# A change to a kernel

A Trainium2 kernel in raw Bass. Each change is traced through the code before it is run; then its result is given, and at the end why.

## The inputs

From the reference program:

~~~python
kernel_name = 'mk_conv_seq_d2_conv_nchw128_r4_f4dc82'
~~~

The reference program's inputs, by name, type and shape:

~~~text
x: float32 [32, 32, 16, 16]
L0_conv_ln1_w: float32 [32]
L0_conv_ln2_w: float32 [32]
L0_conv_dw_w: float32 [16, 1, 3, 3]
L0_conv_dw_b: float32 [16]
L0_conv_qkvl_w: float32 [32, 16, 1, 1]
L0_conv_qkvl_b: float32 [32]
L0_conv_fc1_w: float32 [128, 32, 1, 1]
L0_conv_fc1_b: float32 [128]
L0_conv_pos_w: float32 [128, 1, 3, 3]
L0_conv_pos_b: float32 [128]
L0_conv_fc2_w: float32 [32, 128, 1, 1]
L0_conv_fc2_b: float32 [32]
L1_conv_Wq: float32 [32, 32]
L1_conv_bq: float32 [32]
L1_conv_Wk: float32 [32, 32]
L1_conv_bk: float32 [32]
L1_conv_Wv: float32 [32, 32]
L1_conv_bv: float32 [32]
~~~

## The kernel

This version passes the check below. Parts that the changes do not touch are left out, as marked.

~~~python
from contextlib import ExitStack
import concourse.bass as bass
from concourse import mybir
ALU = mybir.AluOpType
ACT = mybir.ActivationFunctionType
F32 = mybir.dt.float32
AX_X = mybir.AxisListType.X
P = 128
C = 32
G = P // C
B = 32
SIDE = 16
NPIX = SIDE * SIDE
HALVES = 2
SLOTS = B // G
CHUNKS = SLOTS // 2
BANK = 512
C2, C4 = C // 2, C // 4
HID = 128
ROW = SIDE + 1
ROWS = SIDE + 2
IMAGE = ROWS * ROW
INNER = ROW + 1
CLASSES = 4
POOLED = NPIX // 4
QK = 2 * G * C4
LN_EPS = 1e-5
PROBS = 4
TAPS = [(dy, dx) for dy in (-1, 0, 1) for dx in (-1, 0, 1)]
CENTRE = 4
TAP_ORDER = [4, 0, 1, 2, 3, 5, 6, 7, 8]
LOW = (0, 1, 2, 3)
HIGH = (4, 5, 6, 7)
ON_DVE = 0
ON_PE = (1, 2, 3)
PIXEL_ORDER = (1, 2, 0, 3)
UNIT_ROWS = 2 * SIDE + 2
UNIT_STEPS = 2 * 9
def columns(sizes):
    at, out = 0, {}
    for name, n in sizes:
        out[name] = (at, at + n)
        at += n
    return out, at
FIRST_COLS, FIRST_N = columns([("centre", C), ("mean", C), ("ln1_w", 1), ("ln2_w", 1)])
SECOND_COLS, SECOND_N = columns([
    ("qk_w", QK), ("qk_keep", 1), ("qk_one", 1), ("attn_taps", 9 * C), ("attn_b", 1),
    ("pool", CLASSES * P), ("keep", C),
])
THIRD_COLS, THIRD_N = columns([
    ("fc1_w", HID), ("fc1_b", 1), ("taps", 9 * C), ("unit_taps", 9), ("pos_b", G), ("fc2_w", C), ("fc2_rot", G * C),
    ("fc2_b", 1), ("wq", C), ("wk", C), ("wv", P), ("bq", 1), ("bk", 1), ("bv", P),
])
def quadrant(q):
    return slice(C * q, C * (q + 1))
def rotated(g, t):
    return (g + t) % G
def build(nc, x_in, first_in, second_in, third_in, out):
    with ExitStack() as ctx:
        def sb(name, shape):
            return ctx.enter_context(nc.sbuf_tensor(name, shape, F32))
        def sem(name):
            return ctx.enter_context(nc.semaphore(name))
        ps = ctx.enter_context(nc.psum_tensor("ps", [P, 8, BANK], F32))
# ... lines 65 to 68 left out
        eps_col = sb("eps_col", [P, 1])
        npad = sb("npad", [P, (SLOTS + 1) * IMAGE])
        hpad = sb("hpad", [P, (SLOTS * G + 1) * IMAGE])
        parity = sb("parity", [P, CHUNKS, CLASSES * P])
        swapped = sb("swapped", [P, CHUNKS, BANK])
        rstd = sb("rstd", [P, CHUNKS, BANK])
        qk_tok = sb("qk_tok", [P, HALVES, 2 * CLASSES * QK])
        kf = sb("kf", [P, HALVES * 2, G * C])
        qf = sb("qf", [P, HALVES * 2, G * C4])
        att = sb("att", [P, HALVES, G * C4])
        att_max = sb("att_max", [P, HALVES, G])
        att_sum = sb("att_sum", [P, HALVES, G])
        att_inv = sb("att_inv", [P, HALVES, G])
        att_blocks = sb("att_blocks", [P, HALVES, G * C])
        att_turned = sb("att_turned", [P, HALVES, G * C])
        mix_w = sb("mix_w", [P, SLOTS, C])
        res1 = sb("res1", [P, CHUNKS, BANK])
        m = sb("m", [P, CHUNKS, BANK])
        acc = sb("acc", [P, 2 * G, BANK])
        unit = sb("unit", [P, G, 2 * ROWS * SIDE])
        X = sb("X", [P, CHUNKS, BANK])
        v_tok = sb("v_tok", [P, SLOTS, 2 * P])
        prob = sb("prob", [P, PROBS * G, 2 * NPIX])
        smax = sb("smax", [P, SLOTS, 2 * G])
        row_sum = sb("row_sum", [P, SLOTS, 2 * G])
        row_inv = sb("row_inv", [P, SLOTS, 2 * G])
        def c1(name):
            return first[:, FIRST_COLS[name][0]:FIRST_COLS[name][1]]
        def c2(name):
            return second[:, SECOND_COLS[name][0]:SECOND_COLS[name][1]]
        def c3(name):
            return third[:, THIRD_COLS[name][0]:THIRD_COLS[name][1]]
        def slot(buf, s):
            return buf[:, s // 2, (s % 2) * NPIX:(s % 2 + 1) * NPIX]
        def slots(ap):
            return ap.rearrange("p (t n) -> p t n", n=NPIX)
        def in_rows(ap):
            return ap.rearrange("p (y s) -> p y s", s=SIDE)
        def padded(buf, first, n, tap):
            dy, dx = TAPS[tap]
            off = first * IMAGE + INNER + dy * ROW + dx
            return buf[:, off:off + n * IMAGE].rearrange("p (i y s) -> p i y s", i=n, s=ROW)[:, :, 0:SIDE, 0:SIDE]
        def inside(images, tap):
            dy, dx = TAPS[tap]
            return images[:, :, max(0, -dy):SIDE - max(0, dy), max(0, -dx):SIDE - max(0, dx)]
        def pixels(ap):
            return ap.rearrange("p (i y s) -> p i y s", y=SIDE, s=SIDE)
        def h_first(k, g):
            return (G * k + g) * 2
        def two(banks):
            lo, hi = banks
            return ps[:, lo:hi + 1:hi - lo, :]
        def pair(banks, k):
            return two(banks[2 * (k % 2):2 * (k % 2) + 2])[:, :, 0:NPIX]
        def acc_buf(k, g):
            return acc[:, G * (ON_PE.index(k) % 2) + g, :]
        def unit_buf(lo, hi):
            return unit[:, lo:hi, :].rearrange("p u (t n) -> p u t n", t=2)[:, :, :, 0:NPIX]
        def turn_of(k):
            return PIXEL_ORDER.index(k)
        def x_count(s):
            return {1: 1 + s % 2, 2: 3 + s % 2, 0: 5, 3: 6 + s % 2}[s // 2]
        def slot_of_qk(s):
            return {0: 1, 1: 2, 6: 3, 7: 4}[s]
        def slot_turn(s):
            return 2 * turn_of(s // 2) + s % 2
        x_loaded = [sem(f"x_loaded{k}") for k in range(CHUNKS)]
        first_loaded, second_loaded, third_loaded = sem("first_loaded"), sem("second_loaded"), sem("third_loaded")
        eps_set, kf_zeroed, blocks_zeroed, mix_preset = (
            sem("eps_set"), sem("kf_zeroed"), sem("blocks_zeroed"), sem("mix_preset"))
        unit_border_zeroed = sem("unit_border_zeroed")
        centred, squared, var_ready, log_ready, rstd_ready, normed = (
            [sem(f"{name}{ln}") for ln in range(2)]
            for name in ("centred", "squared", "var_ready", "log_ready", "rstd_ready", "normed"))
        parity_split, qk_proj, qk_gelu, k_pooled, q_pooled, q_scaled = (
            sem("parity_split"), sem("qk_proj"), sem("qk_gelu"), sem("k_pooled"), sem("q_pooled"), sem("q_scaled"))
        att_scores, att_shifted, att_exp, mix_ready = (
            sem("att_scores"), sem("att_shifted"), sem("att_exp"), sem("mix_ready"))
        attn_conv, attn_gelu, mixed, res1_ready = (
            sem("attn_conv"), sem("attn_gelu"), sem("mixed"), sem("res1_ready"))
        fc1_done, hid_gelu, conv_done, conv_gelu, unit_step, unit_gelu, hidden_added, fc2_done, X_ready = (
            sem("fc1_done"), sem("hid_gelu"), sem("conv_done"), sem("conv_gelu"), sem("unit_step"), sem("unit_gelu"), sem("hidden_added"),
            sem("fc2_done"), sem("X_ready"))
        qk_of_pair, qk_of_slot, q_ready, k_ready, k_by_vector, v_proj, v_ready = (
            sem("qk_of_pair"), sem("qk_of_slot"), sem("q_ready"), sem("k_ready"), sem("k_by_vector"), sem("v_proj"), sem("v_ready"))
        scores_done, max_ready, exp_done, v_scaled, av_done, y_ready, stored = (
            sem("scores_done"), sem("max_ready"), sem("exp_done"), sem("v_scaled"), sem("av_done"),
            sem("y_ready"), sem("stored"))
        dve_chain, sums_inverted, last_v_scaled = sem("dve_chain"), sem("sums_inverted"), sem("last_v_scaled")
        block = ctx.enter_context(nc.Block())
        @block.sync
        def _(sp):
            def load(k):
                sp.dma_start(x[:, k, :], x_in[:, k * BANK:(k + 1) * BANK]).then_inc(x_loaded[k], 16)
            load(0)
            load(1)
            sp.dma_start(second[:, :], second_in).then_inc(second_loaded, 16)
            load(2)
            load(3)
            sp.dma_start(third[:, :], third_in).then_inc(third_loaded, 16)
            for k in PIXEL_ORDER[:-1]:
                sp.wait_ge(y_ready, 2 * turn_of(k) + 2)
                sp.dma_start(out[:, k * BANK:(k + 1) * BANK], m[:, k, :]).then_inc(stored, 16)
            for s in range(SLOTS - 2, SLOTS):
                sp.wait_ge(y_ready, s + 1)
                sp.dma_start(out[:, s * NPIX:(s + 1) * NPIX], slot(m, s)).then_inc(stored, 16)
            sp.wait_ge(stored, 16 * (CHUNKS + 1))
        @block.gpsimd
        def _(pool):
            pool.memset(eps_col[:, :], LN_EPS).then_inc(eps_set, 1)
            images = hpad[:, h_first(ON_DVE, 0) * IMAGE:(h_first(ON_DVE, G) + 1) * IMAGE]
            rows = images[:, 0:2 * G * IMAGE].rearrange("p (i y s) -> p i y s", i=2 * G, s=ROW)
            below = images[:, IMAGE - ROW:IMAGE - ROW + 2 * G * IMAGE].rearrange("p (i c) -> p i c", i=2 * G)
            pool.memset(images[:, 0:ROW], 0.0).then_inc(unit_border_zeroed, 1)
            pool.memset(below[:, :, 0:2 * ROW], 0.0).then_inc(unit_border_zeroed, 1)
            pool.memset(rows[:, :, 1:SIDE + 1, 0:1], 0.0).then_inc(unit_border_zeroed, 1)
            pool.memset(kf[:, :, :], 0.0).then_inc(kf_zeroed, 1)
            pool.memset(att_blocks[:, :, :], 0.0).then_inc(blocks_zeroed, 1)
            pool.wait_ge(second_loaded, 16)
            pool.tensor_copy(mix_w[:, :, :], c2("keep").unsqueeze(1).to_broadcast([P, SLOTS, C])
                             ).then_inc(mix_preset, 1)
            def scale_values(s):
                pool.wait_ge(sums_inverted, slot_turn(s) + 1)
                v = v_tok[:, s, :].rearrange("p (n c) -> p n c", c=C)
                pool.tensor_tensor(v, v, row_inv[:, s, :].unsqueeze(2).to_broadcast([P, 2 * G, C]), ALU.mult
                                   ).then_inc(v_scaled, 1)
            def add_hidden(g):
                pool.wait_ge(unit_gelu, g // 2 + 1)
                sums = unit[:, g, :].rearrange("p (t y s) -> p t y s", t=2, s=SIDE)[:, :, 0:SIDE, :]
                pool.tensor_tensor(sums, sums, padded(hpad, h_first(ON_DVE, g), 2, CENTRE), ALU.add
                                   ).then_inc(hidden_added, 1)
            scale_values(2)
# ... lines 201 to 206 left out
        def _(pe):
            def centre(ln, k, banks):
                for t in range(2):
                    s = 2 * k + t
                    for g in range(G):
                        last = pe.matmul(ps[quadrant(rotated(g, s)), banks[s % 4], 0:NPIX], c1("centre")[quadrant(g), :],
                                         slot((x, res1)[ln], s)[quadrant(g), :], start=True, stop=True)
                last.then_inc(centred[ln], 1)
            def variance(ln, k, banks):
                pe.wait_ge(squared[ln], k + 1)
                for t in range(2):
                    s = 2 * k + t
                    for g in range(G):
                        q = rotated(g, s)
                        last = pe.matmul(ps[quadrant(g), banks[s % 4], 0:NPIX], c1("mean")[quadrant(q), :],
                                         slot(swapped, s)[quadrant(q), :], start=True, stop=True)
                last.then_inc(var_ready[ln], 1)
            def qk(H, bank):
                for a in range(2):
                    k = 2 * H + a
                    pe.wait_ge(parity_split, CLASSES * (k + 1))
                    for cl in range(CLASSES):
                        at = (a * CLASSES + cl) * QK
                        last = pe.matmul(ps[:, bank, at:at + QK], parity[:, k, cl * P:(cl + 1) * P],
                                         c2("qk_w"), start=True, stop=True)
                last.then_inc(qk_proj, 1)
            def attn_conv_taps(H, lo, hi, banks, rows=range(G)):
                for i in range(lo, hi):
                    tap = TAP_ORDER[i]
                    for t in range(G):
                        s = G * H + t
                        for g in rows:
                            last = pe.matmul(inside(pixels(ps[quadrant(rotated(g, s)), banks[t], 0:NPIX]), tap),
                                             c2("attn_taps")[quadrant(g), tap * C:(tap + 1) * C],
                                             inside(padded(npad[quadrant(g), :], s, 1, tap), tap),
                                             start=i == 0, stop=i == 8)
                if hi == 9:
                    last.then_inc(attn_conv, 1)
            def pool_queries(H, bank):
                pe.wait_ge(qk_gelu, H + 1)
                q_cols = qk_tok[:, H, :].rearrange("p (a k w d) -> p a k w d", a=2, k=CLASSES, w=2)
                for cl in range(CLASSES):
                    last = pe.matmul(ps[:, bank, 0:QK], c2("pool")[:, cl * P:(cl + 1) * P],
                                     q_cols[:, :, cl, 0, :], start=cl == 0, stop=cl == CLASSES - 1)
                last.then_inc(q_pooled, 1)
            def channel_scores(H, banks):
                pe.wait_ge(k_pooled, H + 1)
                pe.wait_ge(q_scaled, H + 1)
                for half in range(2):
                    rows = slice(POOLED * half, POOLED * (half + 1))
                    for a in range(2):
                        for g in range(G):
                            q = rotated(g, 2 * a + half)
                            last = pe.matmul(ps[quadrant(q), banks[half], a * C4:(a + 1) * C4],
                                             kf[rows, 2 * H + a, quadrant(g)],
                                             qf[rows, 2 * H + a, g * C4:(g + 1) * C4], start=True, stop=True)
                last.then_inc(att_scores, 1)
            def mix(H, banks):
                pe.wait_ge(mix_ready, H + 1)
                pe.wait_ge(attn_gelu, 2 * H + 2)
                for t in range(G):
                    s = G * H + t
                    for g in range(G):
                        q = rotated(g, s)
                        last = pe.matmul(ps[quadrant(g), banks[t], 0:NPIX], mix_w[quadrant(q), s, :],
                                         slot(swapped, s)[quadrant(q), :],
                                         start=True, stop=True)
                last.then_inc(mixed, 1)
            def fc1(k, g, bank):
                pe.matmul(ps[:, bank, :], c3("fc1_w")[quadrant(g), :], m[quadrant(g), k, :],
                          start=True, stop=True).then_inc(fc1_done, 1)
            def fc1_by_tiles(k, g, bank):
                for c in range(G):
                    last = pe.matmul(ps[quadrant(c), bank, :], c3("fc1_w")[quadrant(g), c * C:(c + 1) * C],
                                     m[quadrant(g), k, :], start=True, stop=True)
                last.then_inc(fc1_done, 1)
            def fc1_all(k, banks):
                pe.wait_ge(normed[1], k + 1)
                for g in range(G):
                    fc1(k, g, banks[g])
            def conv_taps(k, lo, hi, banks, groups=range(G), rows=range(G)):
                for i in range(lo, hi):
                    tap = TAP_ORDER[i]
                    for g in groups:
                        for r in rows:
                            last = pe.matmul(inside(pixels(ps[quadrant(rotated(r, g)), banks[g], :]), tap),
                                             c3("taps")[quadrant(r), tap * C:(tap + 1) * C],
                                             inside(padded(hpad[quadrant(r), :], h_first(k, g), 2, tap), tap),
                                             start=i == 0, stop=i == 8)
                if hi == 9:
                    last.then_inc(conv_done, 1)
            def fc2_hidden(k, bank):
                for g in range(G):
                    pe.matmul(ps[quadrant(g), bank, :], c3("fc2_w"), padded(hpad, h_first(k, g), 2, CENTRE),
                              start=True, stop=False)
            def fc2_hidden_slots(k, banks):
                for t in range(2):
                    for g in range(G):
                        pe.matmul(ps[quadrant(g), banks[t], 0:NPIX], c3("fc2_w"),
                                  padded(hpad, h_first(k, g) + t, 1, CENTRE), start=True, stop=False)
            def fc2_conv_slots(k, banks):
                for t in range(2):
                    for g in range(G):
                        pe.wait_ge(conv_gelu, G * ON_PE.index(k) + g + 1)
                        last = pe.matmul(ps[quadrant(g), banks[t], 0:NPIX], c3("fc2_rot")[:, g * C:(g + 1) * C],
                                         acc_buf(k, g)[:, t * NPIX:(t + 1) * NPIX], start=False, stop=True)
                    last.then_inc(fc2_done, 1)
            def fc2_conv(k, bank):
                for g in range(G):
                    pe.wait_ge(conv_gelu, G * ON_PE.index(k) + g + 1)
                    last = pe.matmul(ps[quadrant(g), bank, :], c3("fc2_rot")[:, g * C:(g + 1) * C], acc_buf(k, g),
                                     start=False, stop=True)
                last.then_inc(fc2_done, 1)
            def fc2_units(k, bank):
                for g in range(G):
                    pe.wait_ge(hidden_added, g + 1)
                    last = pe.matmul(ps[quadrant(g), bank, :], c3("fc2_w"), unit_buf(g, g + 1)[:, 0, :, :],
                                     start=True, stop=True)
                last.then_inc(fc2_done, 1)
            def project(w, s, bank, half=0):
                for g in range(G):
                    last = pe.matmul(ps[quadrant(rotated(g, s)), bank, half * NPIX:(half + 1) * NPIX],
                                     c3(w)[quadrant(g), :], slot(X, s)[quadrant(g), :],
                                     start=True, stop=True)
                return last
            def queries_and_keys(k, key_banks, query_banks, tap, conv_banks, groups):
                pe.wait_ge(X_ready, x_count(2 * k + 1))
                for t in range(2):
                    project("wk", 2 * k + t, key_banks[t])
                conv_taps(k + 1, tap, tap + 1, conv_banks, groups)
                for t in range(2):
                    last = project("wq", 2 * k + t, query_banks[t], 1)
                last.then_inc(qk_of_pair, 1)
            def query_and_key(s, bank):
                pe.wait_ge(X_ready, x_count(s))
                project("wk", s, bank, 0)
                project("wq", s, bank, 1).then_inc(qk_of_slot, 1)
            def values(k, bank):
                pe.wait_ge(X_ready, x_count(2 * k + 1))
                for t in range(2):
                    for jt in range(2):
                        at = (2 * t + jt) * P
                        last = pe.matmul(ps[:, bank, at:at + P], X[:, k, at:at + P], c3("wv"), start=True, stop=True)
                last.then_inc(v_proj, 1)
            def scores(s, quadrants, banks):
                for jt in range(2):
                    for q in quadrants:
                        last = pe.matmul(ps[:, banks[q], jt * NPIX:(jt + 1) * NPIX],
                                         slot(swapped, s)[quadrant(q), jt * P:(jt + 1) * P],
                                         slot(rstd, s)[quadrant(q), :], start=True, stop=True)
                last.then_inc(scores_done, 1)
            def scores_beside_tap(s, quadrants, banks, tap, conv_banks):
                rows = [r for r in range(G) if r not in quadrants]
                for jt in range(2):
                    for q in quadrants:
                        for c in range(G):
                            at = jt * P + c * C
                            last = pe.matmul(ps[quadrant(c), banks[q], jt * NPIX:(jt + 1) * NPIX],
                                             slot(swapped, s)[quadrant(q), at:at + C],
                                             slot(rstd, s)[quadrant(q), :], start=True, stop=True)
                    if jt == 0:
                        conv_taps(s // 2 + 1, tap, tap + 1, conv_banks, rows=rows)
                last.then_inc(scores_done, 1)
            def weighted_values(s, bank):
                if s < SLOTS - 1:
                    pe.wait_ge(v_scaled, slot_turn(s) + 1)
                for jt in range(2):
                    if s == SLOTS - 1:
                        pe.wait_ge(last_v_scaled, jt + 1)
                    for g in range(G):
                        at = jt * P + g * C
                        last = pe.matmul(ps[quadrant(g), bank, 0:NPIX], v_tok[:, s, at:at + C],
                                         prob[:, G * (slot_turn(s) % PROBS) + g, jt * NPIX:(jt + 1) * NPIX],
                                         start=jt == 0, stop=jt == 1)
                last.then_inc(av_done, 1)
# ... lines 382 to 384 left out
            pe.wait_ge(x_loaded[1], 16)
            centre(0, 1, LOW)
            variance(0, 0, LOW)
            variance(0, 1, LOW)
            pe.wait_ge(x_loaded[2], 16)
            centre(0, 2, HIGH)
            pe.wait_ge(x_loaded[3], 16)
            centre(0, 3, HIGH)
            variance(0, 2, HIGH)
            variance(0, 3, HIGH)
            pe.wait_ge(second_loaded, 16)
            pe.wait_ge(normed[0], 4)
            attn_conv_taps(0, 0, 1, LOW)
            pe.wait_ge(log_ready[0], 3)
            qk(0, 4)
            attn_conv_taps(0, 1, 4, LOW)
            pool_queries(0, 5)
            attn_conv_taps(0, 4, 6, LOW)
            pe.wait_ge(kf_zeroed, 1)
            pe.wait_ge(log_ready[0], 4)
            channel_scores(0, (6, 7))
            attn_conv_taps(0, 6, 9, LOW)
            qk(1, 4)
            mix(0, LOW)
            pool_queries(1, 6)
            pe.wait_ge(res1_ready, 1)
            centre(1, 0, LOW)
            pe.wait_ge(res1_ready, 2)
            centre(1, 1, LOW)
            channel_scores(1, (5, 7))
            variance(1, 0, LOW)
            variance(1, 1, LOW)
            pe.wait_ge(att_shifted, 2)
            attn_conv_taps(1, 0, 3, HIGH)
            attn_conv_taps(1, 3, 5, HIGH)
            pe.wait_ge(third_loaded, 16)
            pe.wait_ge(log_ready[1], 2)
            fc1_all(0, LOW)
            attn_conv_taps(1, 5, 7, HIGH)
            pe.wait_ge(normed[1], 2)
            pe.wait_ge(hid_gelu, 1)
            fc1_by_tiles(1, 0, 0)
            fc1_by_tiles(1, 1, 1)
            attn_conv_taps(1, 7, 8, HIGH, (2, 3))
            pe.wait_ge(hid_gelu, 2)
            fc1_by_tiles(1, 2, 2)
            fc1_by_tiles(1, 3, 3)
            attn_conv_taps(1, 7, 8, HIGH, (0, 1))
            attn_conv_taps(1, 8, 9, HIGH)
            pe.wait_ge(hid_gelu, 4)
            conv_taps(1, 0, 1, LOW)
            pe.wait_ge(attn_gelu, 4)
            mix(1, HIGH)
            conv_taps(1, 1, 3, LOW)
            pe.wait_ge(res1_ready, 3)
            centre(1, 2, HIGH)
            pe.wait_ge(res1_ready, 4)
            centre(1, 3, HIGH)
            conv_taps(1, 3, 4, LOW)
            variance(1, 2, HIGH)
            variance(1, 3, HIGH)
            conv_taps(1, 4, 7, LOW)
            pe.wait_ge(log_ready[1], 4)
            pe.wait_ge(normed[1], 3)
            for g in range(G):
                fc1(2, g, HIGH[g])
            conv_taps(1, 7, 9, LOW)
            pe.wait_ge(hid_gelu, 6)
            conv_taps(2, 0, 1, HIGH)
            pe.wait_ge(normed[1], 4)
            pe.wait_ge(conv_gelu, 2)
            fc1_by_tiles(3, 0, 0)
            fc1_by_tiles(3, 1, 1)
            conv_taps(2, 1, 2, HIGH, rows=(2, 3))
            pe.wait_ge(conv_gelu, 4)
            fc2_hidden_slots(1, (2, 3))
# ... lines 461 to 463 left out
            fc1_by_tiles(3, 3, 1)
            conv_taps(2, 1, 2, HIGH, rows=(0, 1))
            queries_and_keys(1, (2, 3), (2, 3), 2, HIGH, (0, 1))
            conv_taps(2, 2, 3, HIGH, (2, 3))
# ... lines 468 to 551 left out
        def _(act):
            def square(ln, k, banks):
                act.wait_ge(centred[ln], k + 1)
                act.activation(slots(swapped[:, k, :]), pair(banks, k), ACT.Square
                               ).then_inc(squared[ln], 1)
            def inverse_root(ln, k, banks):
                act.wait_ge(var_ready[ln], k + 1)
                act.activation(slots(rstd[:, k, :]), pair(banks, k), ACT.Ln, bias=eps_col[:, :]
                               ).then_inc(log_ready[ln], 1)
                act.wait_ge(log_ready[ln], k + 1)
                act.activation(rstd[:, k, :], rstd[:, k, :], ACT.Exp, scale=-0.5).then_inc(rstd_ready[ln], 1)
            def qk_act(H, bank):
                act.wait_ge(qk_proj, H + 1)
                act.activation(qk_tok[:, H, :], ps[:, bank, :], ACT.Gelu).then_inc(qk_gelu, 1)
            def scale_queries(H, bank):
                act.wait_ge(q_pooled, H + 1)
                act.activation(qf[:, 2 * H:2 * H + 2, :], ps[:, bank, 0:QK].rearrange("p (a d) -> p a d", a=2),
                               ACT.Copy, scale=1.0 / 9.0).then_inc(q_scaled, 1)
            def channel_exp(H):
                act.wait_ge(att_shifted, H + 1)
                act.activation(att[:, H, :], att[:, H, :], ACT.Exp).then_inc(att_exp, 1)
            def attn_act(k, banks):
                act.wait_ge(attn_conv, k // 2 + 1)
                act.activation(slots(swapped[:, k, :]), pair(banks, k), ACT.Gelu,
                               bias=c2("attn_b")).then_inc(attn_gelu, 1)
            def hidden(k, g, banks):
                act.wait_ge(fc1_done, G * k + g + 2)
                act.activation(padded(hpad, h_first(k, g), 4, CENTRE),
                               two(banks).rearrange("p g (t y s) -> p (g t) y s", t=2, s=SIDE),
                               ACT.Gelu, bias=c3("fc1_b")).then_inc(hid_gelu, 1)
            def conv_act(k, banks):
                act.wait_ge(conv_done, ON_PE.index(k) + 1)
                if ON_PE.index(k) >= 2:
                    act.wait_ge(fc2_done, 2)
                for g in range(G):
                    act.activation(acc_buf(k, g), ps[:, banks[g], :], ACT.Gelu, bias=c3("pos_b")[:, g:g + 1]
                                   ).then_inc(conv_gelu, 1)
            def unit_act(g):
                act.wait_ge(unit_step, UNIT_STEPS * (g // 2 + 1))
                both = unit_buf(g, g + 2)
                act.activation(both, both, ACT.Gelu).then_inc(unit_gelu, 1)
            def key(s, bank):
                act.activation(slot(swapped, s), ps[:, bank, 0:NPIX], ACT.Identity, bias=c3("bk")).then_inc(k_ready, 1)
            def keys(k, banks):
                act.wait_ge(qk_of_pair, turn_of(k) + 1)
                key(2 * k, banks[0])
                act.wait_ge(q_ready, 2 * turn_of(k) + 1)
                key(2 * k + 1, banks[1])
            def key_slot(s, bank):
                act.wait_ge(qk_of_slot, slot_of_qk(s))
                key(s, bank)
# ... lines 603 to 613 left out
            def pixel_exp(s, banks, quadrants=range(G), begun=0):
                if slot_turn(s) >= PROBS:
                    act.wait_ge(av_done, slot_turn(s) - PROBS + 1)
                for n, q in enumerate(quadrants, begun):
                    g = (q - s) % G
                    act.wait_ge(max_ready, G * slot_turn(s) + n + 1)
                    for jt in range(2):
                        last = act.activation(prob[:, G * (slot_turn(s) % PROBS) + g, jt * NPIX:(jt + 1) * NPIX],
                                              ps[:, banks[q], jt * NPIX:(jt + 1) * NPIX], ACT.Exp,
                                              bias=smax[:, s, 2 * q + jt:2 * q + jt + 1],
                                              accum_out=row_sum[:, s, jt * G + g:jt * G + g + 1])
                    last.then_inc(exp_done, 1)
# ... lines 626 to 634 left out
            square(0, 3, HIGH)
            inverse_root(0, 2, HIGH)
            inverse_root(0, 3, HIGH)
            act.preload_act_table_set(gelu_tables)
            qk_act(0, 4)
            act.preload_act_table_set(exp_tables)
            scale_queries(0, 5)
            channel_exp(0)
            act.preload_act_table_set(gelu_tables)
            act.wait_ge(second_loaded, 16)
            attn_act(0, LOW)
            attn_act(1, LOW)
            qk_act(1, 4)
            act.preload_act_table_set(exp_tables)
            scale_queries(1, 6)
            square(1, 0, LOW)
            square(1, 1, LOW)
            channel_exp(1)
            inverse_root(1, 0, LOW)
            inverse_root(1, 1, LOW)
            act.preload_act_table_set(gelu_tables)
            act.wait_ge(third_loaded, 16)
            hidden(0, 0, (0, 1))
            hidden(0, 2, (2, 3))
            hidden(1, 0, (0, 1))
            hidden(1, 2, (2, 3))
            attn_act(2, HIGH)
# ... lines 662 to 698 left out
        def _(dve):
            count = [0]
            def link(ins):
                count[0] += 1
                ins.then_inc(dve_chain, 1)
                dve.wait_ge(dve_chain, count[0])
            def normalise_input(k):
                dve.wait_ge(rstd_ready[0], k + 1)
                for s in (2 * k, 2 * k + 1):
                    dve.scalar_tensor_tensor(out=padded(npad, s, 1, CENTRE)[:, 0, :, :], in0=in_rows(slot(x, s)),
                                             scalar=c1("ln1_w"), in1=in_rows(slot(rstd, s)),
                                             op0=ALU.mult, op1=ALU.mult).then_inc(normed[0], 1)
            def split_parities(k):
                dve.wait_ge(normed[0], 2 * (k + 1))
                for cl in range(CLASSES):
                    dve.tensor_scalar(parity[:, k, cl * P:(cl + 1) * P].rearrange("p (t i j) -> p t i j", t=2, j=SIDE // 2),
                                      padded(npad, 2 * k, 2, CENTRE)[:, :, cl // 2::2, cl % 2::2],
                                      c2("qk_keep"), c2("qk_one"), ALU.mult, ALU.add).then_inc(parity_split, 1)
            def pool_keys(H):
                dve.wait_ge(qk_gelu, H + 1)
                k_cols = qk_tok[:, H, :].rearrange("p (a k w g d) -> p a w g d k", a=2, k=CLASSES, w=2, g=G)
                for a in range(2):
                    ins = dve.tensor_reduce(
                        kf[:, 2 * H + a, :].rearrange("p (g c) -> p g c", g=G)[:, :, 0:C4],
                        k_cols[:, a, 1, :, :, :], AX_X, ALU.max)
                ins.then_inc(k_pooled, 1)
            def softmax_in(H, banks):
                dve.wait_ge(att_scores, H + 1)
                lo, hi = banks
                raw = ps[:, lo:hi + 1:hi - lo, 0:2 * C4].rearrange("p h (a d) -> p a h d", a=2)
                peak = att_max[:, H, :].rearrange("p (a h) -> p a h", a=2)
                link(dve.tensor_reduce(peak, raw, AX_X, ALU.max))
                dve.tensor_tensor(att[:, H, :].rearrange("p (a h d) -> p a h d", a=2, h=2), raw,
                                  peak.unsqueeze(3).to_broadcast([P, 2, 2, C4]), ALU.subtract
                                  ).then_inc(att_shifted, 1)
            def softmax_out(H):
                dve.wait_ge(att_exp, H + 1)
                e = att[:, H, :].rearrange("p (t d) -> p t d", t=G)
                link(dve.tensor_reduce(att_sum[:, H, :], e, AX_X, ALU.add))
                link(dve.reciprocal(att_inv[:, H, :], att_sum[:, H, :]))
                link(dve.tensor_tensor(att_blocks[:, H, :].rearrange("p (t c) -> p t c", t=G)[:, :, 0:C4], e,
                                       att_inv[:, H, :].unsqueeze(2).to_broadcast([P, G, C4]), ALU.mult))
                link(dve.transpose(att_turned[:, H, :], att_blocks[:, H, :]))
                dve.tensor_copy(mix_w[:, G * H:G * (H + 1), C - C4:C],
                                att_turned[:, H, :].rearrange("p (t c) -> p t c", t=G)[:, :, 0:C4]
                                ).then_inc(mix_ready, 1)
            def residual(k, banks):
                dve.wait_ge(mixed, k // 2 + 1)
                dve.tensor_tensor(slots(res1[:, k, :]), pair(banks, k), slots(x[:, k, :]), ALU.add
                                  ).then_inc(res1_ready, 1)
            def normalise(k):
                dve.wait_ge(rstd_ready[1], k + 1)
                dve.scalar_tensor_tensor(out=m[:, k, :], in0=res1[:, k, :], scalar=c1("ln2_w"),
                                         in1=rstd[:, k, :], op0=ALU.mult, op1=ALU.mult).then_inc(normed[1], 1)
            def conv_steps(lo, hi):
                for n in range(lo, hi):
                    both, within = divmod(n, UNIT_STEPS)
                    i, g = within // 2, 2 * both + within % 2
                    if within == 0:
                        dve.wait_ge(hid_gelu, G // 2 * ON_DVE + both + 1)
                    tap = TAP_ORDER[i]
                    dy, dx = TAPS[tap]
# ... lines 761 to 771 left out
            def finish_block(k, bank):
                dve.wait_ge(fc2_done, x_count(2 * k + 1))
                dve.scalar_tensor_tensor(out=X[:, k, :], in0=ps[:, bank, :], scalar=c3("fc2_b"), in1=res1[:, k, :],
                                         op0=ALU.add, op1=ALU.add).then_inc(X_ready, 1)
            def finish_block_slot(s, bank):
                dve.wait_ge(fc2_done, x_count(s))
                dve.scalar_tensor_tensor(out=slot(X, s), in0=ps[:, bank, 0:NPIX], scalar=c3("fc2_b"), in1=slot(res1, s),
                                         op0=ALU.add, op1=ALU.add).then_inc(X_ready, 1)
            def key(s, bank):
                dve.tensor_scalar(slot(swapped, s), ps[:, bank, 0:NPIX], c3("bk"), None, ALU.add).then_inc(k_by_vector, 1)
            def query(s, bank, half=1):
                dve.tensor_scalar(slot(rstd, s), ps[:, bank, half * NPIX:(half + 1) * NPIX], c3("bq"), None, ALU.add
                                  ).then_inc(q_ready, 1)
            def queries(k, banks):
                dve.wait_ge(qk_of_pair, turn_of(k) + 1)
                query(2 * k + 1, banks[1])
                dve.wait_ge(k_ready, 2 * turn_of(k) + 1)
                query(2 * k, banks[0])
            def key_and_query(s, bank):
                dve.wait_ge(qk_of_slot, slot_of_qk(s))
                key(s, bank)
                query(s, bank)
            def scale_values_by_tokens(s, jt):
                dve.wait_ge(exp_done, G * slot_turn(s) + 2 * (jt + 1))
                link(dve.reciprocal(row_inv[:, s, jt * G:(jt + 1) * G], row_sum[:, s, jt * G:(jt + 1) * G]))
                v = v_tok[:, s, jt * P:(jt + 1) * P].rearrange("p (n c) -> p n c", c=C)
                dve.tensor_tensor(v, v, row_inv[:, s, jt * G:(jt + 1) * G].unsqueeze(2).to_broadcast([P, G, C]), ALU.mult
                                  ).then_inc(last_v_scaled, 1)
            def values(k, bank):
                dve.wait_ge(v_proj, turn_of(k) + 1)
                dve.tensor_tensor(v_tok[:, 2 * k:2 * k + 2, :].rearrange("p t (j c) -> p (t j) c", j=2),
                                  ps[:, bank, :].rearrange("p (n c) -> p n c", c=P),
                                  c3("bv").unsqueeze(1).to_broadcast([P, 4, P]), ALU.add).then_inc(v_ready, 1)
            def maxima(s, quadrants, banks, scored):
                dve.wait_ge(scores_done, scored)
                for q in quadrants:
                    dve.tensor_reduce(smax[:, s, 2 * q:2 * q + 2], ps[:, banks[q], :].rearrange("p (j i) -> p j i", j=2),
                                      AX_X, ALU.max, negate=True).then_inc(max_ready, 1)
            def maxima_of_two(s, q, banks, scored):
                dve.wait_ge(scores_done, scored)
                dve.tensor_reduce(smax[:, s, 2 * q:2 * q + 4], two(banks[q:q + 2]).rearrange("p b (j i) -> p (b j) i", j=2),
                                  AX_X, ALU.max, negate=True).then_inc(max_ready, 2)
            def invert_sums(s):
                dve.wait_ge(exp_done, G * (slot_turn(s) + 1))
                dve.reciprocal(row_inv[:, s, :], row_sum[:, s, :]).then_inc(sums_inverted, 1)
            def finish(s, bank):
                dve.wait_ge(av_done, slot_turn(s) + 1)
                dve.tensor_tensor(slot(m, s), ps[:, bank, 0:NPIX], slot(X, s), ALU.add).then_inc(y_ready, 1)
            dve.wait_ge(first_loaded, 16)
            for k in range(CHUNKS):
                dve.wait_ge(x_loaded[k], 16)
                normalise_input(k)
                if k == 0:
                    dve.wait_ge(second_loaded, 16)
                split_parities(k)
            dve.wait_ge(kf_zeroed, 1)
            pool_keys(0)
            softmax_in(0, (6, 7))
            dve.wait_ge(blocks_zeroed, 1)
            dve.wait_ge(mix_preset, 1)
            softmax_out(0)
            pool_keys(1)
            residual(0, LOW)
            residual(1, LOW)
            softmax_in(1, (5, 7))
            softmax_out(1)
            normalise(0)
            normalise(1)
            dve.wait_ge(third_loaded, 16)
            dve.wait_ge(unit_border_zeroed, 3)
            conv_steps(0, 8)
            residual(2, HIGH)
            residual(3, HIGH)
            conv_steps(8, 13)
            normalise(2)
            conv_steps(13, 14)
            normalise(3)
# ... lines 849 to 908 left out
def kernel(x, L0_conv_ln1_w, L0_conv_ln2_w, L0_conv_dw_w, L0_conv_dw_b, L0_conv_qkvl_w, L0_conv_qkvl_b,
           L0_conv_fc1_w, L0_conv_fc1_b, L0_conv_pos_w, L0_conv_pos_b, L0_conv_fc2_w, L0_conv_fc2_b,
           L1_conv_Wq, L1_conv_bq, L1_conv_Wk, L1_conv_bk, L1_conv_Wv, L1_conv_bv):
    import numpy as np
    import concourse.bacc as bacc
    from concourse.bass_utils import run_bass_kernel_spmd
    f = np.float32
    def arr(a):
        return np.asarray(a)
    def stacked(a):
        return np.tile(arr(a).reshape(C, -1), (G, 1))
    def diagonals(taps):
        n = len(taps)
        out = np.zeros((n, 9, C), f)
        out[np.arange(n), :, np.arange(n) % C] = taps
        return out
    def turned(a):
        a = arr(a).reshape(G, C, -1)
        return np.stack([np.concatenate([a[(q - g) % G] for q in range(G)]) for g in range(G)], 1)
    side2 = SIDE // 2
    pool = np.zeros((P, CLASSES, P), f)
    for cl in range(CLASSES):
        for half in range(2):
            for i in range(side2):
                for j in range(side2):
                    for a in ((i,) if cl // 2 == 0 else (i - 1, i)):
                        for b in ((j,) if cl % 2 == 0 else (j - 1, j)):
                            if a >= 0 and b >= 0:
                                pool[half * POOLED + a * side2 + b, cl, half * POOLED + i * side2 + j] = 1
    qk_keep = np.ones((P, 1), f)
    qk_keep[0] = 0
    qk_one = np.zeros((P, 1), f)
    qk_one[0] = 1
    dw = arr(L0_conv_dw_w).reshape(C2, 9)
    wall = arr(L0_conv_qkvl_w).reshape(4, C4, C2)
    ball = arr(L0_conv_qkvl_b).reshape(4, C4)
    attn_taps = np.zeros((C, 9, C), f)
    attn_taps[np.arange(C2), :, C2 + np.arange(C2)] = dw
    attn_taps[C2:, CENTRE, 0:C4] = wall[2].T
    attn_taps[C2:, CENTRE, C4:C2] = wall[3].T
    attn_b = np.concatenate([ball[2], ball[3], arr(L0_conv_dw_b)])
    keep = np.zeros((C, C), f)
    keep[C2 + np.arange(C2), np.arange(C2)] = 1
    keep[C4 + np.arange(C4), C2 + np.arange(C4)] = 1
    qk_w = np.zeros((P, 2, G, C4), f)
    for g in range(G):
        for which in range(2):
            qk_w[C * g + C2:C * (g + 1), which, g] = wall[which].T
            qk_w[0, which, g] = ball[which]
    wv = np.zeros((P, P), f)
    for g in range(G):
        wv[C * g:C * (g + 1), C * g:C * (g + 1)] = arr(L1_conv_Wv).T
    fc2_w = arr(L0_conv_fc2_w).reshape(C, HID).T
    def side_by_side(cols, n, **parts):
        out = np.zeros((P, n), f)
        for name, (a, b) in cols.items():
            out[:, a:b] = parts[name].reshape(P, b - a)
        return out
    first = side_by_side(FIRST_COLS, FIRST_N, centre=stacked(np.eye(C, dtype=f) - f(1) / f(C)),
                         mean=stacked(np.full((C, C), f(1) / f(C))),
                         ln1_w=stacked(L0_conv_ln1_w), ln2_w=stacked(L0_conv_ln2_w))
    second = side_by_side(SECOND_COLS, SECOND_N, qk_w=qk_w, qk_keep=qk_keep, qk_one=qk_one,
                          attn_taps=stacked(attn_taps), attn_b=stacked(attn_b), pool=pool,
                          keep=stacked(keep))
    third = side_by_side(THIRD_COLS, THIRD_N, fc1_w=stacked(arr(L0_conv_fc1_w).reshape(HID, C).T),
# ... lines 974 to 977 left out
                         bv=np.broadcast_to(np.tile(arr(L1_conv_bv), G), (P, P)))
    xs = arr(x).reshape(G, SLOTS, C, NPIX).transpose(0, 2, 1, 3).reshape(P, CHUNKS * BANK)
    nc = bacc.Bacc("TRN2", target_bir_lowering=False, num_devices=1)
    arrays = {"x_in": np.ascontiguousarray(xs), "first_in": first, "second_in": second, "third_in": third}
    args = [nc.dram_tensor(n, a.shape, F32, kind="ExternalInput").ap() for n, a in arrays.items()]
    args.append(nc.dram_tensor("y", (P, CHUNKS * BANK), F32, kind="ExternalOutput").ap())
# ... lines 984 to 988 left out
~~~

## The check

Each version is built for the chip and then run in the instruction-level simulator with its race detector on. The run must end, and the outputs must be finite and agree with the reference within bounds. A version can fail by a data race, a semaphore race, a deadlock, NaN or inf, wrong values, a read of memory that it has not written, or a refusal by the build. The simulator fills memory that was never written with NaN and refuses most reads of bytes that still belong to an earlier tile. The race detector takes semaphore waits and drains, with what follows from them, as order. Queue order serves between TensorE's matmuls and transposes, except in the row-tile case below; on another engine it does not order a compute instruction's write after an earlier compute instruction's read, whatever the distance. It also counts as data races, when nothing orders them, two engines on one PSUM bank and 32-partition quadrant, reads included; two matmuls from different row tiles of one tiling mode into one bank and quadrant; and two Pool instructions in which different Q7 cores both read or both write the same 16 partitions, the cores being counted from each operand's start partition. A wait on an engine's compute instruction covers its earlier compute instructions. Most reads of SBUF or PSUM bytes last written under another tensor's name are refused, padding included.

## Change 1, to the kernel above

~~~diff
--- before.py
+++ after.py
@@ -29,6 +29,9 @@
 TAPS = [(dy, dx) for dy in (-1, 0, 1) for dx in (-1, 0, 1)]
 CENTRE = 4
 TAP_ORDER = [4, 0, 1, 2, 3, 5, 6, 7, 8]
+ATTN_SINGLES = (4, 3, 5)
+ATTN_PAIRS = ((0, 6), (1, 7), (2, 8))
+PAIR_RUN = 3 * IMAGE + SIDE * ROW
 LOW = (0, 1, 2, 3)
 HIGH = (4, 5, 6, 7)
 ON_DVE = 0
@@ -44,7 +47,7 @@
     return out, at
 FIRST_COLS, FIRST_N = columns([("centre", C), ("mean", C), ("ln1_w", 1), ("ln2_w", 1)])
 SECOND_COLS, SECOND_N = columns([
-    ("qk_w", QK), ("qk_keep", 1), ("qk_one", 1), ("attn_taps", 9 * C), ("attn_b", 1),
+    ("qk_w", QK), ("qk_keep", 1), ("qk_one", 1), ("attn_taps", 6 * C), ("attn_b", 1),
     ("pool", CLASSES * P), ("keep", C),
 ])
 THIRD_COLS, THIRD_N = columns([
@@ -90,6 +93,7 @@
         v_tok = sb("v_tok", [P, SLOTS, 2 * P])
         prob = sb("prob", [P, PROBS * G, 2 * NPIX])
         smax = sb("smax", [P, SLOTS, 2 * G])
+        npairs = prob[:, :, :].rearrange("p a n -> p (a n)")
         row_sum = sb("row_sum", [P, SLOTS, 2 * G])
         row_inv = sb("row_inv", [P, SLOTS, 2 * G])
         def c1(name):
@@ -137,6 +141,8 @@
         eps_set, kf_zeroed, blocks_zeroed, mix_preset = (
             sem("eps_set"), sem("kf_zeroed"), sem("blocks_zeroed"), sem("mix_preset"))
         unit_border_zeroed = sem("unit_border_zeroed")
+        npad_rows_zeroed = sem("npad_rows_zeroed")
+        pairs_placed = [sem(f"pairs_placed{H}") for H in range(HALVES)]
         centred, squared, var_ready, log_ready, rstd_ready, normed = (
             [sem(f"{name}{ln}") for ln in range(2)]
             for name in ("centred", "squared", "var_ready", "log_ready", "rstd_ready", "normed"))
@@ -166,6 +172,18 @@
             load(2)
             load(3)
             sp.dma_start(third[:, :], third_in).then_inc(third_loaded, 16)
+            def place_pairs(H):
+                sp.wait_ge(normed[0], 4 * (H + 1))
+                at = G * H * IMAGE
+                for q in range(G):
+                    taken = npad[C * q:C * q + C2, :]
+                    sp.dma_start(npairs[C * q:C * q + C2, at:at + PAIR_RUN],
+                                 taken[:, at:at + PAIR_RUN]).then_inc(pairs_placed[H], 16)
+                    sp.dma_start(npairs[C * q + C2:C * (q + 1), at:at + PAIR_RUN],
+                                 taken[:, at + 2 * ROW:at + 2 * ROW + PAIR_RUN]).then_inc(pairs_placed[H], 16)
+            sp.wait_ge(npad_rows_zeroed, 3)
+            place_pairs(0)
+            place_pairs(1)
             for k in PIXEL_ORDER[:-1]:
                 sp.wait_ge(y_ready, 2 * turn_of(k) + 2)
                 sp.dma_start(out[:, k * BANK:(k + 1) * BANK], m[:, k, :]).then_inc(stored, 16)
@@ -182,6 +200,11 @@
             pool.memset(images[:, 0:ROW], 0.0).then_inc(unit_border_zeroed, 1)
             pool.memset(below[:, :, 0:2 * ROW], 0.0).then_inc(unit_border_zeroed, 1)
             pool.memset(rows[:, :, 1:SIDE + 1, 0:1], 0.0).then_inc(unit_border_zeroed, 1)
+            between = npad[:, IMAGE - ROW:IMAGE - ROW + SLOTS * IMAGE].rearrange("p (i c) -> p i c", i=SLOTS)
+            pool.memset(npad[:, 0:ROW], 0.0).then_inc(npad_rows_zeroed, 1)
+            pool.memset(between[:, :, 0:2 * ROW], 0.0).then_inc(npad_rows_zeroed, 1)
+            left = npad[:, 0:SLOTS * IMAGE].rearrange("p (i y s) -> p i y s", i=SLOTS, s=ROW)[:, :, 1:SIDE + 1, 0:1]
+            pool.memset(left, 0.0).then_inc(npad_rows_zeroed, 1)
             pool.memset(kf[:, :, :], 0.0).then_inc(kf_zeroed, 1)
             pool.memset(att_blocks[:, :, :], 0.0).then_inc(blocks_zeroed, 1)
             pool.wait_ge(second_loaded, 16)
@@ -221,26 +244,36 @@
                         last = pe.matmul(ps[quadrant(g), banks[s % 4], 0:NPIX], c1("mean")[quadrant(q), :],
                                          slot(swapped, s)[quadrant(q), :], start=True, stop=True)
                 last.then_inc(var_ready[ln], 1)
-            def qk(H, bank):
-                for a in range(2):
-                    k = 2 * H + a
-                    pe.wait_ge(parity_split, CLASSES * (k + 1))
-                    for cl in range(CLASSES):
-                        at = (a * CLASSES + cl) * QK
-                        last = pe.matmul(ps[:, bank, at:at + QK], parity[:, k, cl * P:(cl + 1) * P],
-                                         c2("qk_w"), start=True, stop=True)
+            def qk(k, bank):
+                pe.wait_ge(parity_split, CLASSES * (k + 1))
+                for cl in range(CLASSES):
+                    at = (k % 2 * CLASSES + cl) * QK
+                    last = pe.matmul(ps[:, bank, at:at + QK], parity[:, k, cl * P:(cl + 1) * P],
+                                     c2("qk_w"), start=True, stop=True)
                 last.then_inc(qk_proj, 1)
-            def attn_conv_taps(H, lo, hi, banks, rows=range(G)):
+            def attn_singles(H, lo, hi, banks):
                 for i in range(lo, hi):
-                    tap = TAP_ORDER[i]
+                    tap = ATTN_SINGLES[i]
+                    for t in range(G):
+                        s = G * H + t
+                        for g in range(G):
+                            pe.matmul(inside(pixels(ps[quadrant(rotated(g, s)), banks[t], 0:NPIX]), tap),
+                                      c2("attn_taps")[quadrant(g), i * C:(i + 1) * C],
+                                      inside(padded(npad[quadrant(g), :], s, 1, tap), tap),
+                                      start=i == 0, stop=False)
+            def attn_pairs(H, lo, hi, banks, rows=range(G)):
+                pe.wait_ge(pairs_placed[H], 16 * 2 * G)
+                for i in range(lo, hi):
+                    above, below = ATTN_PAIRS[i]
+                    beside = (above + below) // 2
                     for t in range(G):
                         s = G * H + t
                         for g in rows:
-                            last = pe.matmul(inside(pixels(ps[quadrant(rotated(g, s)), banks[t], 0:NPIX]), tap),
-                                             c2("attn_taps")[quadrant(g), tap * C:(tap + 1) * C],
-                                             inside(padded(npad[quadrant(g), :], s, 1, tap), tap),
-                                             start=i == 0, stop=i == 8)
-                if hi == 9:
+                            last = pe.matmul(inside(pixels(ps[quadrant(rotated(g, s)), banks[t], 0:NPIX]), beside),
+                                             c2("attn_taps")[quadrant(g), (3 + i) * C:(4 + i) * C],
+                                             inside(padded(npairs[quadrant(g), :], s, 1, above), beside),
+                                             start=False, stop=i == 2)
+                if hi == 3:
                     last.then_inc(attn_conv, 1)
             def pool_queries(H, bank):
                 pe.wait_ge(qk_gelu, H + 1)
@@ -394,43 +427,43 @@
             variance(0, 3, HIGH)
             pe.wait_ge(second_loaded, 16)
             pe.wait_ge(normed[0], 4)
-            attn_conv_taps(0, 0, 1, LOW)
+            attn_singles(0, 0, 2, LOW)
             pe.wait_ge(log_ready[0], 3)
             qk(0, 4)
-            attn_conv_taps(0, 1, 4, LOW)
+            qk(1, 4)
+            attn_singles(0, 2, 3, LOW)
             pool_queries(0, 5)
-            attn_conv_taps(0, 4, 6, LOW)
+            pe.wait_ge(log_ready[0], 4)
+            qk(2, 7)
             pe.wait_ge(kf_zeroed, 1)
-            pe.wait_ge(log_ready[0], 4)
-            channel_scores(0, (6, 7))
-            attn_conv_taps(0, 6, 9, LOW)
-            qk(1, 4)
+            channel_scores(0, (5, 6))
+            attn_pairs(0, 0, 3, LOW)
+            qk(3, 7)
             mix(0, LOW)
-            pool_queries(1, 6)
+            pool_queries(1, 4)
             pe.wait_ge(res1_ready, 1)
             centre(1, 0, LOW)
             pe.wait_ge(res1_ready, 2)
             centre(1, 1, LOW)
-            channel_scores(1, (5, 7))
+            channel_scores(1, (5, 6))
             variance(1, 0, LOW)
             variance(1, 1, LOW)
             pe.wait_ge(att_shifted, 2)
-            attn_conv_taps(1, 0, 3, HIGH)
-            attn_conv_taps(1, 3, 5, HIGH)
+            attn_singles(1, 0, 3, HIGH)
             pe.wait_ge(third_loaded, 16)
             pe.wait_ge(log_ready[1], 2)
             fc1_all(0, LOW)
-            attn_conv_taps(1, 5, 7, HIGH)
+            attn_pairs(1, 0, 1, HIGH)
             pe.wait_ge(normed[1], 2)
             pe.wait_ge(hid_gelu, 1)
             fc1_by_tiles(1, 0, 0)
             fc1_by_tiles(1, 1, 1)
-            attn_conv_taps(1, 7, 8, HIGH, (2, 3))
+            attn_pairs(1, 1, 2, HIGH, (2, 3))
             pe.wait_ge(hid_gelu, 2)
             fc1_by_tiles(1, 2, 2)
             fc1_by_tiles(1, 3, 3)
-            attn_conv_taps(1, 7, 8, HIGH, (0, 1))
-            attn_conv_taps(1, 8, 9, HIGH)
+            attn_pairs(1, 1, 2, HIGH, (0, 1))
+            attn_pairs(1, 2, 3, HIGH)
             pe.wait_ge(hid_gelu, 4)
             conv_taps(1, 0, 1, LOW)
             pe.wait_ge(attn_gelu, 4)
@@ -561,7 +594,7 @@
                 act.wait_ge(log_ready[ln], k + 1)
                 act.activation(rstd[:, k, :], rstd[:, k, :], ACT.Exp, scale=-0.5).then_inc(rstd_ready[ln], 1)
             def qk_act(H, bank):
-                act.wait_ge(qk_proj, H + 1)
+                act.wait_ge(qk_proj, 2 * (H + 1))
                 act.activation(qk_tok[:, H, :], ps[:, bank, :], ACT.Gelu).then_inc(qk_gelu, 1)
             def scale_queries(H, bank):
                 act.wait_ge(q_pooled, H + 1)
@@ -644,9 +677,9 @@
             act.wait_ge(second_loaded, 16)
             attn_act(0, LOW)
             attn_act(1, LOW)
-            qk_act(1, 4)
+            qk_act(1, 7)
             act.preload_act_table_set(exp_tables)
-            scale_queries(1, 6)
+            scale_queries(1, 4)
             square(1, 0, LOW)
             square(1, 1, LOW)
             channel_exp(1)
@@ -826,14 +859,14 @@
                 split_parities(k)
             dve.wait_ge(kf_zeroed, 1)
             pool_keys(0)
-            softmax_in(0, (6, 7))
+            softmax_in(0, (5, 6))
             dve.wait_ge(blocks_zeroed, 1)
             dve.wait_ge(mix_preset, 1)
             softmax_out(0)
             pool_keys(1)
             residual(0, LOW)
             residual(1, LOW)
-            softmax_in(1, (5, 7))
+            softmax_in(1, (5, 6))
             softmax_out(1)
             normalise(0)
             normalise(1)
@@ -942,10 +975,14 @@
     dw = arr(L0_conv_dw_w).reshape(C2, 9)
     wall = arr(L0_conv_qkvl_w).reshape(4, C4, C2)
     ball = arr(L0_conv_qkvl_b).reshape(4, C4)
-    attn_taps = np.zeros((C, 9, C), f)
-    attn_taps[np.arange(C2), :, C2 + np.arange(C2)] = dw
-    attn_taps[C2:, CENTRE, 0:C4] = wall[2].T
-    attn_taps[C2:, CENTRE, C4:C2] = wall[3].T
+    attn_taps = np.zeros((C, 6, C), f)
+    for i, tap in enumerate(ATTN_SINGLES):
+        attn_taps[np.arange(C2), i, C2 + np.arange(C2)] = dw[:, tap]
+    for i, both in enumerate(ATTN_PAIRS):
+        for side, tap in enumerate(both):
+            attn_taps[C2 * side + np.arange(C2), 3 + i, C2 + np.arange(C2)] = dw[:, tap]
+    attn_taps[C2:, 0, 0:C4] = wall[2].T
+    attn_taps[C2:, 0, C4:C2] = wall[3].T
     attn_b = np.concatenate([ball[2], ball[3], arr(L0_conv_dw_b)])
     keep = np.zeros((C, C), f)
     keep[C2 + np.arange(C2), np.arange(C2)] = 1
~~~

### Trace

1. The hunks in order.
 - Constants: `ATTN_SINGLES`, `ATTN_PAIRS`, `PAIR_RUN` = 3·306+16·17 = 1190.
 - `attn_taps` shrinks from 9·C to 6·C columns in `second`.
 - `npairs` is a flat view of `prob`, 16·512 = 8192 floats per partition.
 - New semaphores: `npad_rows_zeroed`, `pairs_placed[0..1]`.
 - SP: `place_pairs(H)`, 8 DMAs each from `npad` to `npairs`.
 - Pool: three memsets of the `npad` borders.
 - PE: `qk` per k instead of per H; `attn_conv_taps` becomes `attn_singles` and `attn_pairs`.
 - PE sequence: banks 4, 5, 6, 7 are dealt out differently.
 - ACT: `qk_act` waits for twice the count; bank 7 for H=1, and bank 4 for `scale_queries(1)`.
 - DVE: `softmax_in` on (5,6) for both halves.
 - Host: the weights of `attn_taps` are repacked.

2. Do the memsets cover what the DMAs read, and miss what DVE writes? An image has 306 elements; its data pixel (y,s) lies at 306i+18+17y+s, so 18..288.
 - `npad[:, 0:ROW]` writes 0..16.
 - `between` starts at 289 and per image writes 34: row 17 of image i and row 0 of image i+1. The last is 2431..2464, and the sliced range ends at 2737, inside 9·306 = 2754.
 - `left` writes column 0 of rows 1..16: 17, 34, ..., 272.
 Together with the data, 0..2464 is fully written. The sets are disjoint from the DVE writes, element by element. All three start at partition 0 over 128 partitions, so each Q7 core keeps its own 16.

3. DMA ranges. H=0: lower half reads 0..1189, shifted half 34..1223; four images end at 1224. H=1: at = 1224, reading up to 2447. `sp.wait_ge(normed[0], 4 * (H + 1))` covers slots 0..3, then 0..7, since DVE increments once per slot. `sp.wait_ge(npad_rows_zeroed, 3)` covers all three memsets. No later printed line writes `npad`. Every source byte is written and ordered.

4. Destination ranges and reads. `attn_pairs` reads `padded(npairs, s, 1, above)`, offset 306s+1+dx. For s=0, dx=-1, the columns start at 1, so the first element is 1. For s=3, dx=0, the last is 919+255+15 = 1189; dx=+1 has columns 0..14 and ends at 920+255+14 = 1189. Destination 0..1189 is written. For s=7 the last is 1224+1189 = 2413, again the last byte written. The nominal slice ends within 8192. `PAIR_RUN` fits exactly.

5. Meaning of the pair. Partition 32q+c holds npad[c,x]; 32q+16+c holds npad[c,x+34], from `at + 2 * ROW`. At offset dy=-1 the first half gives the row above, the second the row below. At y=0 the upper reads row 0 and at y=15 the lower reads row 17, both zeroed. The column clipping uses `beside` = 3, 4, 5 for dx = -1, 0, 1 on both output and input. Shapes agree: 16 by 15 or 16 by 16.

6. Weights. Singles take columns i·C for taps 4, 3, 5; pairs take (3+i)·C. The host writes dw of the first tap to rows 0..15 and of the second to rows 16..31, both into output columns 16+c. `wall[2].T` and `wall[3].T` go to index 0, the centre tap. All nine taps appear once. The assigned shapes are (16,) and (16, 8), as indexed. 192 columns match 6·C.

7. Accumulation. `start=i == 0` belongs to the centre tap, which covers all 256 columns of each bank and quadrant; all else is start=False. The Trainium skill's PSUM page says `first_mm` clears bits over the bank and written quadrants only. Within one bank, each quadrant gets its start from one g, so no group clears another. Row tile g always writes quadrant rotated(g,s), in singles and pairs alike: one row tile per bank and quadrant.

8. `pairs_placed`: 8 DMAs by 16 = 128, and the wait is 16·2·4 = 128. An intermediate sum cannot meet it, and each half has its own semaphore. The DMA page's rule that only the full count means landed data is kept.

9. The alias with `prob`. Could ACT overwrite `npairs` while PE still reads? `attn_act(2, HIGH)` waits `attn_conv` ≥ 2, incremented by the last H=1 pair matmul; the printed PE order puts scores after this, and `pixel_exp` waits on `max_ready`, which follows `scores_done`. A wait on PE covers its earlier reads, and those had waited on the DMAs. The body of `pixel_exp_by_tokens` is left out, but it belongs to the later scores phase. The tensor is still named `prob`, so no foreign name arises.

10. `qk` counts. k=0: bank 4 columns 0..255; k=1: 256..511; k=2 and 3 likewise in bank 7. `qk_proj` goes 1, 2, 3, 4; `qk_act` waits 2 and 4. `parity_split` waits are 4, 8, 12, 16.

11. Banks, first half. Bank 4: k=2's variance read by ACT is over at `log_ready[0]` ≥ 3. Bank 5 for `pool_queries(0, 5)`: the same wait. Bank 7 for `qk(2, 7)` and bank 6 for scores: `log_ready[0]` ≥ 4 stands in front of both. Bank 5 is reused by `channel_scores(0, (5, 6))` after `q_scaled` ≥ 1, when ACT has read it. `ps[:, 5:7:1]` gives the two banks to DVE. While DVE reads 5 and 6, PE uses LOW, 7 and 4.

12. Banks, second half. Does `pool_queries(1, 4)` meet ACT's read of bank 4? `qk_gelu` ≥ 1 was already waited on. `channel_scores(1, (5, 6))` overwrites what `softmax_in(0)` reads: `k_pooled` ≥ 2 comes from `pool_keys(1)`, after `softmax_out(0)` on DVE, so those reads are finished. The two halves with different row tiles go to different banks. `attn_singles(1, 0, 3, HIGH)`: bank 4 freed by `q_scaled` ≥ 2, bank 7 by `qk_gelu` ≥ 2, banks 5 and 6 by `att_shifted` ≥ 2. Slots 4..7 of `npad` are covered by `parity_split` ≥ 16.

13. Is there a cycle? PE at `attn_pairs(0, ...)` needs SP, which needs Pool's early memsets (before Pool's first wait) and `normed[0]` ≥ 4, already reached. SP's second half needs `normed[0]` ≥ 8, which DVE reaches in its first loop without later PE work. `pool_keys(0)` needs `qk(0)` and `qk(1)`, both ahead of `channel_scores(0)`. ACT's `attn_act(0)` needs the pairs, then `qk_act(1, 7)` needs `qk(3, 7)`, which precedes `mix(0)`. `mix(0)` needs `softmax_out(0)`, whose exponent ACT issues before `attn_act(0)`. `pool_queries(1, 4)` then finds `qk_gelu` = 2 coming. SP's output stores come later and block nothing. No cycle appears.

14. Could PE's early reads of `npad` touch Pool's border bytes with no wait? Taps 4, 3, 5 through `inside` touch columns 1..16 of rows 1..16 only, so they stay off the memset bytes. The removed waits: none vanishes; `kf_zeroed` still precedes `channel_scores(0)`, and `log_ready[0]` ≥ 4 moved earlier.

15. Weighing. No printed line gives a fault. The riskiest new access is the pair matmul's read of the `prob` bytes, closed by `pe.wait_ge(pairs_placed[H], 16 * 2 * G)` and the exact 1190-element run; the later overwrite is closed by the `attn_conv` chain. The forecast is that the version should pass, with some doubt left for the omitted lines.

Verdict before the run: it passes the check (chance of passing: 90 in 100).

### Result

The version passed the check. It also gave the right result on a Trainium2 chip.

## Why change 1 passed

A near version read memory that it had not written, or went out of bounds:

~~~text
RuntimeError: Attempt to read data for sbuf tensor npad (id: 11) accessed memory that's partially uninitialized
~~~

From that version to this one:

~~~diff
--- before.py
+++ after.py
@@ -182,5 +182,5 @@
                     sp.dma_start(npairs[C * q + C2:C * (q + 1), at:at + PAIR_RUN],
                                  taken[:, at + 2 * ROW:at + 2 * ROW + PAIR_RUN]).then_inc(pairs_placed[H], 16)
-            sp.wait_ge(npad_rows_zeroed, 2)
+            sp.wait_ge(npad_rows_zeroed, 3)
             place_pairs(0)
             place_pairs(1)
@@ -204,4 +204,6 @@
             pool.memset(npad[:, 0:ROW], 0.0).then_inc(npad_rows_zeroed, 1)
             pool.memset(between[:, :, 0:2 * ROW], 0.0).then_inc(npad_rows_zeroed, 1)
+            left = npad[:, 0:SLOTS * IMAGE].rearrange("p (i y s) -> p i y s", i=SLOTS, s=ROW)[:, :, 1:SIDE + 1, 0:1]
+            pool.memset(left, 0.0).then_inc(npad_rows_zeroed, 1)
             pool.memset(kf[:, :, :], 0.0).then_inc(kf_zeroed, 1)
             pool.memset(att_blocks[:, :, :], 0.0).then_inc(blocks_zeroed, 1)
~~~

The easiest place to break is the DMA source in `place_pairs`. It copies a contiguous run, `taken[:, at:at + PAIR_RUN]`, with `PAIR_RUN` = 3·306 + 16·17 = 1190. The run therefore crosses the border bytes of `npad` as well as the pixels.

The normalisation writes only elements 18+17y+s of each image. The first two memsets write row 0 and rows 17/0 between images (0..16, then 289..322 and so on). Column 0 of rows 1 to 16, at 17, 34, …, 272, is written by no other printed line. `pool.memset(left, 0.0)` writes it, and `sp.wait_ge(npad_rows_zeroed, 3)` orders that memset before the DMAs. Elements 0..2464 are then all written, and the DMAs read at most up to 2447.

The near version lacked that memset and waited for 2. Its message names `npad` as "partially uninitialized". It does not name the instruction; the reader is likely the first DMA of `place_pairs(0)`, which meets element 17. The rule, that unwritten memory may as a rule not be read, comes from the check.

The matmuls do not use those bytes: `inside(..., beside)` clips them away. So the memset serves the copy, not the arithmetic. The near version on a chip: not run.

On the destination side, `pe.wait_ge(pairs_placed[H], 16 * 2 * G)` demands all 128 increments. The DMA skill page says that only the full count means the data has landed.

The trace in hindsight. The forecast was right. Step 2 decided it, with step 3: it counted column 0 (17, 34, ..., 272) as written by `left`, found 0..2464 complete, and tied all three memsets to the wait. The near version failed on exactly those bytes. Step 15 named the read of the `prob` bytes as the riskiest access instead; the near run points to the copy's source, which the trace had already closed.



Step 9 rested in part on left-out lines: neither the name `pixel_exp_by_tokens` nor any call of `scores` or `pixel_exp` is printed, so its "printed PE order" for the scores is an inference. The pass settles, for the simulator, that no unseen line there races with `npairs`, and that the bank reshuffle and the order of waits hold. The right result on a chip was reported separately.

To carry over. When clipped reads of a padded buffer are replaced by a contiguous DMA copy of it, list every element in the run, border columns included, and find the write and the wait for each, even where later matmuls skip those bytes.
